# Reordering the destination one-hot construction on ScalarE in the edge-counting stage (`dst_hots` in `counts_and_x1`)

A Trainium2 kernel in raw Bass, reviewed for correctness before it was run.

## The reference

~~~python
import numpy as np
import jax
import jax.numpy as jnp
def _softmax(x, axis=-1):
    return jax.nn.softmax(x, axis=axis)
def _gelu(x):
    return jax.nn.gelu(x, approximate=True)
def _silu(x):
    return jax.nn.silu(x)
def _sigmoid(x):
    return jax.nn.sigmoid(x)
def _layernorm(x, axis=-1, eps=1e-05):
    m = jnp.mean(x, axis=axis, keepdims=True)
    v = jnp.var(x, axis=axis, keepdims=True)
    return (x - m) / jnp.sqrt(v + eps)
def _scatter_add(tgt, idx, src, axis=0):
    return tgt.at[idx].add(src)
def _segment_sum(src, seg, n):
    return jax.ops.segment_sum(src, seg, n)
kernel_name = 'mk_gnn_resnorm_d2_gnn_r8_9e4f00'
def setup_inputs(seed: int=0):
    np.random.seed(seed)
    _w = jnp.asarray
    def _rec_inputs():
        import jax
        import jax.numpy as jnp
        _gk = jax.random.key(seed)
        x = -0.0001126 + 1 * jax.random.normal(jax.random.fold_in(_gk, 1), (1250, 768), jnp.float32)
        src = jax.random.randint(jax.random.fold_in(_gk, 2), (20000,), 0, 1250, jnp.int32)
        dst = jax.random.randint(jax.random.fold_in(_gk, 3), (20000,), 0, 1250, jnp.int32)
        _o = jnp.argsort(dst, stable=True)
        src = src[_o]
        dst = dst[_o]
        edge_weight1 = -0.00472126 + 0.997171 * jax.random.normal(jax.random.fold_in(_gk, 13), (20000, 1), jnp.float32)
        return (x, src, dst, edge_weight1)
    x, src, dst, edge_weight1 = _rec_inputs()
    def _L0_gnn_setup():
        import jax, jax.numpy as jnp
        import numpy as np
        N, E, D, H, C = (1250, 12500, 768, 4, 192)
        NEG_SLOPE = 0.2
        def gat_conv(x, src, dst, W, a_src, a_dst, b):
            h = (x @ W).reshape(N, H, C)
            as_n = (h * a_src).sum(-1)
            ad_n = (h * a_dst).sum(-1)
            e = jax.nn.leaky_relu(as_n[src] + ad_n[dst], NEG_SLOPE)
            m = jax.ops.segment_max(e, dst, num_segments=N)
            p = jnp.exp(e - m[dst])
            s = jax.ops.segment_sum(p, dst, num_segments=N)
            alpha = p / (s[dst] + 1e-16)
            out = jax.ops.segment_sum(alpha[:, :, None] * h[src], dst, num_segments=N)
            return out.reshape(N, H * C) + b
        key = jax.random.key(seed)
        ks = jax.random.split(key, 16)
        w = lambda k, shape: jax.random.normal(k, shape, dtype=jnp.float32) * 0.02
        inp = {}
        inp['x'] = jax.random.normal(ks[0], (N, D), dtype=jnp.float32)
        inp['edge_index'] = jax.random.randint(ks[1], (2, E), 0, N, dtype=jnp.int32)
        inp['batch'] = jnp.zeros((N,), dtype=jnp.int32)
        inp['edge_attr'] = jax.random.normal(ks[2], (E, 1), dtype=jnp.float32)
        inp['W_ah'] = w(ks[3], (D, D))
        inp['b_ah'] = jnp.zeros((D,), jnp.float32)
        for i in range(3):
            inp[f'W{i}'] = w(ks[4 + 3 * i], (D, H * C))
            inp[f'a_src{i}'] = w(ks[5 + 3 * i], (H, C))
            inp[f'a_dst{i}'] = w(ks[6 + 3 * i], (H, C))
            inp[f'b{i}'] = jnp.zeros((H * C,), jnp.float32)
        inp['W_out'] = w(ks[13], (3 * D, D))
        inp['b_out'] = jnp.zeros((D,), jnp.float32)
        return inp
    _L0_gnn_all = _L0_gnn_setup()
    _L0_gnn_in = {k: v for k, v in _L0_gnn_all.items() if k in ('W_ah', 'b_ah', 'W0', 'a_src0', 'a_dst0', 'b0', 'W1', 'a_src1', 'a_dst1', 'b1', 'W2', 'a_src2', 'a_dst2', 'b2', 'W_out', 'b_out')}
    del _L0_gnn_all
    def _L1_gnn_setup():
        import jax, jax.numpy as jnp
        import numpy as np
        N_NODES = 1250
        N_EDGES = 10000
        IN_DIM, HID, OUT_DIM, HEADS = (768, 512, 768, 4)
        NEG_SLOPE = 0.2
        def _gat_layer(x, src, dst, W, a_src, a_dst, b, heads, d_out, concat):
            N = x.shape[0]
            h = (x @ W).reshape(N, heads, d_out)
            as_n = jnp.einsum('nhd,hd->nh', h, a_src)
            ad_n = jnp.einsum('nhd,hd->nh', h, a_dst)
            e = jax.nn.leaky_relu(as_n[src] + ad_n[dst], NEG_SLOPE)
            e_max = jax.lax.stop_gradient(jax.ops.segment_max(e, dst, num_segments=N))
            ex = jnp.exp(e - e_max[dst])
            denom = jax.ops.segment_sum(ex, dst, num_segments=N)
            alpha = ex / (denom[dst] + 1e-16)
            msg = alpha[:, :, None] * h[src]
            out = jax.ops.segment_sum(msg, dst, num_segments=N)
            out = out.reshape(N, heads * d_out) if concat else out.mean(axis=1)
            return out + b
        key = jax.random.key(seed)
        ks = jax.random.split(key, 10)
        g = 0.05
        return {'x': jax.random.normal(ks[0], (N_NODES, IN_DIM), jnp.float32), 'edge_index': jax.random.randint(ks[1], (2, N_EDGES), 0, N_NODES, jnp.int64), 'W1': jax.random.normal(ks[2], (IN_DIM, HEADS * HID), jnp.float32) * g, 'a1_src': jax.random.normal(ks[3], (HEADS, HID), jnp.float32) * g, 'a1_dst': jax.random.normal(ks[4], (HEADS, HID), jnp.float32) * g, 'b1': jnp.zeros((HEADS * HID,), jnp.float32), 'W2': jax.random.normal(ks[5], (HEADS * HID, OUT_DIM), jnp.float32) * g, 'a2_src': jax.random.normal(ks[6], (1, OUT_DIM), jnp.float32) * g, 'a2_dst': jax.random.normal(ks[7], (1, OUT_DIM), jnp.float32) * g, 'b2': jnp.zeros((OUT_DIM,), jnp.float32)}
    _L1_gnn_all = _L1_gnn_setup()
    _L1_gnn_in = {k: v for k, v in _L1_gnn_all.items() if k in ('W1', 'a1_src', 'a1_dst', 'b1', 'W2', 'a2_src', 'a2_dst', 'b2')}
    del _L1_gnn_all
    return {'x': x, 'src': src, 'dst': dst, 'edge_weight1': edge_weight1, 'L0_gnn_W_ah': _L0_gnn_in['W_ah'], 'L0_gnn_b_ah': _L0_gnn_in['b_ah'], 'L0_gnn_W0': _L0_gnn_in['W0'], 'L0_gnn_a_src0': _L0_gnn_in['a_src0'], 'L0_gnn_a_dst0': _L0_gnn_in['a_dst0'], 'L0_gnn_b0': _L0_gnn_in['b0'], 'L0_gnn_W1': _L0_gnn_in['W1'], 'L0_gnn_a_src1': _L0_gnn_in['a_src1'], 'L0_gnn_a_dst1': _L0_gnn_in['a_dst1'], 'L0_gnn_b1': _L0_gnn_in['b1'], 'L0_gnn_W2': _L0_gnn_in['W2'], 'L0_gnn_a_src2': _L0_gnn_in['a_src2'], 'L0_gnn_a_dst2': _L0_gnn_in['a_dst2'], 'L0_gnn_b2': _L0_gnn_in['b2'], 'L0_gnn_W_out': _L0_gnn_in['W_out'], 'L0_gnn_b_out': _L0_gnn_in['b_out'], 'L1_gnn_W1': _L1_gnn_in['W1'], 'L1_gnn_a1_src': _L1_gnn_in['a1_src'], 'L1_gnn_a1_dst': _L1_gnn_in['a1_dst'], 'L1_gnn_b1': _L1_gnn_in['b1'], 'L1_gnn_W2': _L1_gnn_in['W2'], 'L1_gnn_a2_src': _L1_gnn_in['a2_src'], 'L1_gnn_a2_dst': _L1_gnn_in['a2_dst'], 'L1_gnn_b2': _L1_gnn_in['b2']}
def reference(x, src, dst, edge_weight1, L0_gnn_W_ah, L0_gnn_b_ah, L0_gnn_W0, L0_gnn_a_src0, L0_gnn_a_dst0, L0_gnn_b0, L0_gnn_W1, L0_gnn_a_src1, L0_gnn_a_dst1, L0_gnn_b1, L0_gnn_W2, L0_gnn_a_src2, L0_gnn_a_dst2, L0_gnn_b2, L0_gnn_W_out, L0_gnn_b_out, L1_gnn_W1, L1_gnn_a1_src, L1_gnn_a1_dst, L1_gnn_b1, L1_gnn_W2, L1_gnn_a2_src, L1_gnn_a2_dst, L1_gnn_b2):
    import jax
    import jax.numpy as jnp
    def _L0_gnn_ref(x, edge_index, batch, edge_attr, W_ah, b_ah, W0, a_src0, a_dst0, b0, W1, a_src1, a_dst1, b1, W2, a_src2, a_dst2, b2, W_out, b_out):
        import jax, jax.numpy as jnp
        import numpy as np
        N, E, D, H, C = (1250, 12500, 768, 4, 192)
        NEG_SLOPE = 0.2
        def gat_conv(x, src, dst, W, a_src, a_dst, b):
            h = (x @ W).reshape(N, H, C)
            as_n = (h * a_src).sum(-1)
            ad_n = (h * a_dst).sum(-1)
            e = jax.nn.leaky_relu(as_n[src] + ad_n[dst], NEG_SLOPE)
            m = jax.ops.segment_max(e, dst, num_segments=N)
            p = jnp.exp(e - m[dst])
            s = jax.ops.segment_sum(p, dst, num_segments=N)
            alpha = p / (s[dst] + 1e-16)
            out = jax.ops.segment_sum(alpha[:, :, None] * h[src], dst, num_segments=N)
            return out.reshape(N, H * C) + b
        loops = jnp.arange(N, dtype=edge_index.dtype)
        src = jnp.concatenate([edge_index[0], loops])
        dst = jnp.concatenate([edge_index[1], loops])
        x1 = jax.nn.relu(x @ W_ah + b_ah)
        xs = [jax.nn.relu(gat_conv(x1, src, dst, W, a_s, a_d, b)) for W, a_s, a_d, b in ((W0, a_src0, a_dst0, b0), (W1, a_src1, a_dst1, b1), (W2, a_src2, a_dst2, b2))]
        node_emb = jnp.concatenate(xs, axis=1)
        return jax.nn.relu(node_emb @ W_out + b_out)
    def _L1_gnn_ref(x, edge_index, W1, a1_src, a1_dst, b1, W2, a2_src, a2_dst, b2):
        import jax, jax.numpy as jnp
        import numpy as np
        N_NODES = 1250
        N_EDGES = 10000
        IN_DIM, HID, OUT_DIM, HEADS = (768, 512, 768, 4)
        NEG_SLOPE = 0.2
        def _gat_layer(x, src, dst, W, a_src, a_dst, b, heads, d_out, concat):
            N = x.shape[0]
            h = (x @ W).reshape(N, heads, d_out)
            as_n = jnp.einsum('nhd,hd->nh', h, a_src)
            ad_n = jnp.einsum('nhd,hd->nh', h, a_dst)
            e = jax.nn.leaky_relu(as_n[src] + ad_n[dst], NEG_SLOPE)
            e_max = jax.lax.stop_gradient(jax.ops.segment_max(e, dst, num_segments=N))
            ex = jnp.exp(e - e_max[dst])
            denom = jax.ops.segment_sum(ex, dst, num_segments=N)
            alpha = ex / (denom[dst] + 1e-16)
            msg = alpha[:, :, None] * h[src]
            out = jax.ops.segment_sum(msg, dst, num_segments=N)
            out = out.reshape(N, heads * d_out) if concat else out.mean(axis=1)
            return out + b
        N = x.shape[0]
        loops = jnp.arange(N, dtype=edge_index.dtype)
        src = jnp.concatenate([edge_index[0], loops])
        dst = jnp.concatenate([edge_index[1], loops])
        h = _gat_layer(x, src, dst, W1, a1_src, a1_dst, b1, HEADS, HID, True)
        h = jax.nn.elu(h)
        out = _gat_layer(h, src, dst, W2, a2_src, a2_dst, b2, 1, OUT_DIM, False)
        return out
    edge_index = jnp.stack([src, dst])
    batch0 = jnp.zeros((1250,), jnp.int32)
    x = _layernorm(x + _L0_gnn_ref(x, edge_index, batch0, edge_weight1, L0_gnn_W_ah, L0_gnn_b_ah, L0_gnn_W0, L0_gnn_a_src0, L0_gnn_a_dst0, L0_gnn_b0, L0_gnn_W1, L0_gnn_a_src1, L0_gnn_a_dst1, L0_gnn_b1, L0_gnn_W2, L0_gnn_a_src2, L0_gnn_a_dst2, L0_gnn_b2, L0_gnn_W_out, L0_gnn_b_out), axis=-1)
    x = _layernorm(x + _L1_gnn_ref(x, edge_index, L1_gnn_W1, L1_gnn_a1_src, L1_gnn_a1_dst, L1_gnn_b1, L1_gnn_W2, L1_gnn_a2_src, L1_gnn_a2_dst, L1_gnn_b2), axis=-1)
    return x
_drawn_inputs = setup_inputs
def setup_inputs(seed=0):
    import zlib
    import numpy as np
    out = dict(_drawn_inputs(seed))
    spreads = {'L0_gnn_b_ah': (0.0, 0.298),
     'L0_gnn_b0': (0.0, 0.1),
     'L0_gnn_b1': (0.0, 0.1),
     'L0_gnn_b2': (0.0, 0.1),
     'L0_gnn_b_out': (0.0, 0.1),
     'L1_gnn_b1': (0.0, 0.1),
     'L1_gnn_b2': (0.0, 0.1)}
    factors = {'L0_gnn_a_src0': 64.0,
     'L0_gnn_a_dst0': 64.0,
     'L0_gnn_a_src1': 64.0,
     'L0_gnn_a_dst1': 64.0,
     'L0_gnn_a_src2': 64.0,
     'L0_gnn_a_dst2': 64.0}
    for name, (base, spread) in spreads.items():
        noise = np.random.default_rng([zlib.crc32(name.encode()), seed]).standard_normal(out[name].shape)
        drawn = base * np.exp(spread * noise) if base else spread * noise
        out[name] = jnp.asarray(drawn.astype(out[name].dtype))
    for name, factor in factors.items():
        out[name] = (out[name] * factor).astype(out[name].dtype)
    return out
~~~

## The kernel before

This version passed the check below.

Parts that the change does not touch are left out, as marked.

~~~python
import concourse.bass as bass
from concourse import mybir
from contextlib import ExitStack
F32 = mybir.dt.float32
F32R = mybir.dt.float32r
BF16 = mybir.dt.bfloat16
U16 = mybir.dt.uint16
I16 = mybir.dt.int16
I32 = mybir.dt.int32
ALU = mybir.AluOpType
ACT = mybir.ActivationFunctionType
AX = mybir.AxisListType
N = 1250
D = 768
E = 20000
T = 125
NT = N // T
KD = D // 128
RUN = 4
ER = E // (RUN * T)
SLOPE = 0.2
EPS = 1e-5
NO_EDGE = -3e38
H0, C0 = 4, 192
CONVS = 3
PAIR = 2 * C0
# ... lines 27 to 29 left out
DH = N // 2
NH = NT // 2
K1 = H1 * C1 // 128
KO = CONVS * D // 128
class Core:
# ... lines 35 to 37 left out
    def tools(self, ctx):
        nc, n = self.nc, self.stages
        self.stages += 1
        sb = lambda name, shape, dt: ctx.enter_context(nc.sbuf_tensor(f"{name}_{n}", shape, dt))
        pb = lambda name, shape: ctx.enter_context(nc.psum_tensor(f"{name}_{n}", shape, F32))
        sems = []
        def sem(name):
            sems.append(nc.alloc_semaphore(f"{name}_{n}"))
# ... lines 46 to 57 left out
waits_done = [None]
def dma_in_two(eng, out, in_, sem):
    for rows in (slice(0, 112), slice(112, T)):
        eng.dma_start(out[rows], in_[rows]).then_inc(sem, 16)
class Chain:
    def __init__(self, eng, sem):
        self.eng, self.sem, self.n = eng, sem, 0
    def __call__(self, ins):
        self.n += 1
        ins.then_inc(self.sem, 1)
        self.eng.wait_ge(self.sem, self.n)
def counts_and_x1(nc, core, src, dst, x, w_ah, b_ah, w_gat, a_gat):
    ident, CT, G, x1T = core.ident, core.CT, core.G, core.x1T
    BT = 2 * T
    NB = NT // 2
    CH = [(0, 418), (418, 416), (834, 416)]
    with ExitStack() as ctx:
        sb, pb, sem = core.tools(ctx)
        dst_ends = sb("dst_ends", [ER, 2], F32)
        ends_row = sb("ends_row", [128, 2, ER], F32)
        edge_col = sb("edge_col", [T, 2, RUN, 2 * ER], F32)
        spare = CT[0:1, :, :].rearrange("p t n -> p (t n)")[:, 0:2 * 5 * NT * ER].bitcast(F32) \
            .rearrange("p (a t e) -> p a t e", a=5, t=NT)
        meets, meets_b, meets_c = (spare[:, i] for i in range(3))
        tile_lo, run_no = (spare[:, i].bitcast(I32) for i in (3, 4))
        range_f = sb("range_f", [1, 3, NT], F32)
        ones_row = sb("ones_row", [1, NT], F32)
        range_i = sb("range_i", [1, 3, NT], I32)
        node_no = sb("node_no", [T, N], I16)
        src_hot = sb("src_hot", [T, RUN, N], BF16)
        dst_hot = sb("dst_hot", [T, RUN, T], BF16)
        apart = sb("dst_apart", [T, RUN, T], BF16)
        one_col = sb("one_col", [T, 1], F32)
        band = sb("band", [T, 2 * N - T], BF16)
        ident_b = sb("ident_b", [T, T], BF16)
        zeros_b = sb("zeros_b", [T, T], BF16)
        count_row = sb("count_row", [T, N], F32)
        edge_f = count_row[0:ER, 0:2 * RUN * T].rearrange("p (a e) -> p a e", a=2)
        w_raw = core.G_room[:, NT - 3:NT, :].rearrange("p t n -> p (t n)")[:, 0:4 * D].bitcast(F32).rearrange("p (a d) -> p a d", a=2)
        w_hi = sb("w_hi", [128, KD, D], F32R)
        w_lo = sb("w_lo", [128, KD, D], F32R)
        bias = sb("bias_ah", [128, KD], F32)
        x_in = sb("x_in", [T, 2, D], F32)
        xT_hi = sb("xT_hi", [128, KD, BT], F32R)
        xT_lo = sb("xT_lo", [128, KD, BT], F32R)
        x1_f = sb("x1_f", [128, 2, 2 * BT], F32)
        edge_i = x1_f[0:ER].rearrange("p a n -> p (a n)")[:, 0:2 * RUN * T].bitcast(I32).rearrange("p (a e) -> p a e", a=2)
        p_count = pb("p_count", [T, 3, 512])
        p_turn = pb("p_turn", [128, 3, 512])
        p_x = pb("p_x", [128, 2, 512])
        edges_in = sem("edges_in")
        w_in = [sem(f"w_in{i}") for i in range(2)]
        bias_in = sem("bias_in")
        consts = sem("consts")
        steps = sem("steps")
        edges_turned = sem("edges_turned")
        cols_ready = sem("cols_ready")
        ranges_ready = sem("ranges_ready")
        hot_ready = sem("hot_ready")
        hot_free = sem("hot_free")
        one_set = sem("one_set")
        dst_apart = sem("dst_apart")
        dst_ready = sem("dst_ready")
        counted = sem("counted")
        row_staged = sem("row_staged")
        mask_done = sem("mask_done")
        row_turned = sem("row_turned")
        ct_done = sem("ct_done")
        w_split = sem("w_split")
        x_loaded = sem("x_loaded")
        x_turned = sem("x_turned")
        xhi_done = sem("xhi_done")
        xlo_done = sem("xlo_done")
        x1_summed = sem("x1_summed")
        x1_relu = sem("x1_relu")
        x1_hi_done = sem("x1_hi_done")
        x1_lo_done = sem("x1_lo_done")
        weighed = ScoreWeights(nc, sb, sem, "wa0_by", 1, PAIR, 3, CONVS * H0 // 2 * KD, KD, 2)
        block = ctx.enter_context(nc.Block())
        @block.sync
        def _(sp):
            sp.dma_start(edge_i[:, 0, :], src.rearrange("(p e) -> p e", e=RUN * T)).then_inc(edges_in, 16)
            sp.dma_start(edge_i[:, 1, :], dst.rearrange("(p e) -> p e", e=RUN * T)).then_inc(edges_in, 16)
            dma_in_two(sp, x_in[:], rows_of(x)[:, 0:2, :], x_loaded)
            sp.dma_start(bias[:], b_ah).then_inc(bias_in, 16)
            for k in range(KD):
                if k >= 2:
                    sp.wait_ge(w_split, 2 * (k - 1))
                sp.dma_start(w_raw[:, k % 2, :], w_ah[k * 128:(k + 1) * 128, :]).then_inc(w_in[k % 2], 16)
            for b in range(1, NB):
                sp.wait_ge(x_turned, 3 * b)
                dma_in_two(sp, x_in[:], rows_of(x)[:, 2 * b:2 * b + 2, :], x_loaded)
        @block.gpsimd
        def _(pool):
            pool.iota(node_no[:], [[1, N]], base=0, channel_multiplier=0).then_inc(consts, 1)
            pool.iota(tile_lo, [[T, NT], [0, ER]], base=0, channel_multiplier=0).then_inc(consts, 1)
            pool.iota(run_no, [[0, NT], [1, ER]], base=0, channel_multiplier=0).then_inc(consts, 1)
            for m in (band, ident_b, zeros_b):
                pool.memset(m[:], 0.0).then_inc(consts, 1)
            pool.wait_ge(consts, 6)
            pool.affine_select(out=ident_b[:], in_=ident_b[:], compare_op=ALU.not_equal, fill=1.0, base=0,
                               pattern=[[-1, T]], channel_multiplier=1).then_inc(consts, 1)
            pool.affine_select(out=band[:], in_=band[:], compare_op=ALU.not_equal, fill=1.0, base=N - T,
                               pattern=[[-1, 2 * N - T]], channel_multiplier=1).then_inc(consts, 1)
            pool.memset(one_col[:], 1.0).then_inc(one_set, 1)
            for k in range(KD):
                pool.wait_ge(w_in[k % 2], 16 * (k // 2 + 1))
                pool.tensor_copy(w_hi[:, k, :], w_raw[:, k % 2, :]).then_inc(w_split, 1)
                pool.wait_ge(w_split, 2 * k + 1)
                pool.tensor_tensor(w_lo[:, k, :], w_raw[:, k % 2, :], w_hi[:, k, :].bitcast(F32),
                                   ALU.subtract).then_inc(w_split, 1)
            weighed.loads(pool, lambda n: w_gat[n // KD, n % KD * 128:(n % KD + 1) * 128, :].rearrange("p (u c) -> p u c", u=1),
                          lambda g: a_gat[g:g + 1].rearrange("o a c -> o (a c)").broadcast_to([128, 2 * PAIR]))
        @block.vector
        def _(dve):
            v = nc.vector
            step = Chain(dve, steps)
            dve.wait_ge(edges_in, 32)
            step(v.tensor_copy(edge_f, edge_i))
            step(v.tensor_reduce(out=dst_ends[:, 0:1], in_=edge_f[:, 1, :], axis=AX.X, op=ALU.min))
            step(v.tensor_reduce(out=dst_ends[:, 1:2], in_=edge_f[:, 1, :], axis=AX.X, op=ALU.max))
            dve.wait_ge(edges_turned, 1)
            v.tensor_copy(edge_col[:, :, :, 0:ER],
                          p_turn[0:T, 0, 0:2 * RUN * ER].rearrange("p (a b c) -> p a b c", a=2, b=RUN)).then_inc(cols_ready, 1)
            step(v.tensor_copy(ends_row[:], p_turn[:, 1, 0:2 * ER].rearrange("p (a c) -> p a c", a=2)))
            dve.wait_ge(consts, 3)
            least = ends_row[0:1, 0:1, :].broadcast_to([1, NT, ER])
            most = ends_row[0:1, 1:2, :].broadcast_to([1, NT, ER])
            step(v.tensor_tensor(meets, most, tile_lo, ALU.is_ge))
            step(v.scalar_tensor_tensor(meets_b, tile_lo, float(T), least, ALU.add, ALU.is_gt))
            step(v.tensor_tensor(meets, meets, meets_b, ALU.mult))
            step(v.scalar_tensor_tensor(meets_b, run_no, float(-ER), meets, ALU.add, ALU.mult))
            step(v.scalar_tensor_tensor(meets_c, run_no, 1.0, meets, ALU.add, ALU.mult))
            step(v.tensor_reduce(out=range_f[:, 0, :], in_=meets_b, axis=AX.X, op=ALU.min))
            step(v.tensor_reduce(out=range_f[:, 1, :], in_=meets_c, axis=AX.X, op=ALU.max))
            step(v.tensor_scalar(range_f[:, 0, :], range_f[:, 0, :], float(ER), float(ER - 1), ALU.add, ALU.min))
            step(v.tensor_tensor(range_f[:, 1, :], range_f[:, 1, :], range_f[:, 0, :], ALU.subtract))
            step(v.tensor_scalar(range_f[:, 1, :], range_f[:, 1, :], 1.0, None, ALU.max))
            step(v.memset(ones_row[:], 1.0))
            step(v.tensor_tensor_scan(range_f[:, 2, :], ones_row[:], range_f[:, 1, :], 0.0, ALU.mult, ALU.add))
            step(v.tensor_tensor(range_f[:, 2, :], range_f[:, 2, :], range_f[:, 1, :], ALU.subtract))
            v.tensor_copy(range_i[:], range_f[:]).then_inc(ranges_ready, 1)
            dve.wait_ge(ranges_ready, 1)
            dve.wait_ge(cols_ready, 1)
            def one_hots(t):
                first = dve.value_load(range_i[0:1, 0, bass.ds(t, 1)], min_val=0, max_val=ER - 1)
                count = dve.value_load(range_i[0:1, 1, bass.ds(t, 1)], min_val=1, max_val=ER)
                before = dve.value_load(range_i[0:1, 2, bass.ds(t, 1)], min_val=0, max_val=ER * NT)
                with dve.Fori(0, count) as j:
                    for h in range(RUN):
                        dve.wait_ge(hot_free, (before + j) * RUN + (h + 1))
                        at = bass.ds(first + j, 1)
                        v.tensor_scalar(src_hot[:, h, :], node_no[:], edge_col[:, 0, h, at], None, ALU.is_equal).then_inc(hot_ready, 1)
            def mask(t):
                dve.wait_ge(row_staged, t + 1)
                v.tensor_scalar(G[:, bass.ds(t, 1), :], count_row[:].rearrange("p (o n) -> p o n", o=1),
                                0.0, NO_EDGE, ALU.is_equal, ALU.mult).then_inc(mask_done, 1)
            def score_weights(t):
                for n in range(weighed.chunks * t // NT, weighed.chunks * (t + 1) // NT):
                    weighed.reduce(dve, n, lambda kind, j: core.wa0[:, n % KD, kind, n // KD * 2 + j:n // KD * 2 + j + 1])
            def rest_of_x(b, g):
                dve.wait_ge(xhi_done, b * 3 + (g + 1))
                v.tensor_tensor(xT_lo[:, 2 * g:2 * g + 2, :],
                                p_x[:, g % 2, 0:2 * BT].rearrange("p (k n) -> p k n", k=2),
                                xT_hi[:, 2 * g:2 * g + 2, :].bitcast(F32), ALU.subtract).then_inc(xlo_done, 1)
            def rest_of_x1(b, g):
                dve.wait_ge(x1_hi_done, b * 3 + (g + 1))
                at = bass.ds(b * BT, BT)
                v.tensor_tensor(x1T[1][:, 2 * g:2 * g + 2, at],
                                x1_f[:, g % 2, :].rearrange("p (k n) -> p k n", k=2),
                                x1T[0][:, 2 * g:2 * g + 2, at].bitcast(F32), ALU.subtract).then_inc(x1_lo_done, 1)
            rest_of_x(0, 0)
            for b in range(NB):
                one_hots(b * 2)
                rest_of_x(b, 1)
                rest_of_x(b, 2)
                score_weights(2 * b)
                mask(b * 2)
                rest_of_x1(b, 0)
                one_hots(b * 2 + 1)
                score_weights(2 * b + 1)
                mask(b * 2 + 1)
                rest_of_x1(b, 1)
                rest_of_x1(b, 2)
                if b + 1 < NB:
                    rest_of_x(b + 1, 0)
        @block.scalar
        def _(act):
            nc.scalar.sem_inc(mask_done, 1)
            act.wait_ge(bias_in, 16)
            act.wait_ge(one_set, 1)
            act.wait_ge(cols_ready, 1)
            act.wait_ge(ranges_ready, 1)
            def dst_hots(t):
                first = act.value_load(range_i[0:1, 0, bass.ds(t, 1)], min_val=0, max_val=ER - 1)
                count = act.value_load(range_i[0:1, 1, bass.ds(t, 1)], min_val=1, max_val=ER)
                before = act.value_load(range_i[0:1, 2, bass.ds(t, 1)], min_val=0, max_val=ER * NT)
                with act.Fori(0, count) as j:
                    at = bass.ds(first + j, 1)
                    for h in range(RUN):
                        act.wait_ge(hot_free, (before + j) * RUN + (h + 1))
                        nc.scalar.activation(apart[:, h, :], node_no[:, bass.ds(t * T, T)], ACT.Square,
                                             bias=edge_col[:, 1, h, at], scale=-1.0).then_inc(dst_apart, 1)
                        act.wait_ge(dst_apart, (before + j) * RUN + (h + 1))
                        nc.scalar.activation(dst_hot[:, h, :], apart[:, h, :], ACT.Relu, bias=one_col[:], scale=-1.0).then_inc(dst_ready, 1)
            def stage_row(t):
                act.wait_ge(counted, t + 1)
                act.wait_ge(mask_done, t + 1)
                act.wait_ge(row_turned, t * 3 + 1)
                for i, (a, w) in enumerate(CH):
                    last = nc.scalar.activation(count_row[:, a:a + w], p_count[:, i, 0:w], ACT.Copy)
                last.then_inc(row_staged, 1)
            def keep_turned(t):
                for i in range(3):
                    k = 4 if i < 2 else 2
                    act.wait_ge(row_turned, t * 3 + (i + 2))
                    nc.scalar.activation(CT[:, 4 * i:4 * i + k, bass.ds(t * T, T)],
                                         p_turn[0:T, i, 0:k * T].rearrange("p (k q) -> p k q", q=T),
                                         ACT.Copy).then_inc(ct_done, 1)
            def round_x(b, g):
                act.wait_ge(x_turned, b * 3 + (g + 1))
                nc.scalar.activation(xT_hi[:, 2 * g:2 * g + 2, :],
                                     p_x[:, g % 2, 0:2 * BT].rearrange("p (k n) -> p k n", k=2),
                                     ACT.Copy).then_inc(xhi_done, 1)
            def keep_x1(b, g):
                act.wait_ge(x1_summed, b * 3 + (g + 1))
                if g == 0 and b:
                    act.wait_ge(x1_lo_done, b * 3)
                if g == 2:
                    act.wait_ge(x1_lo_done, b * 3 + 1)
                if g == 1 and b:
                    act.wait_ge(x1_lo_done, b * 3 - 1)
                for m in range(2):
                    last = nc.scalar.activation(x1_f[:, g % 2, m * BT:(m + 1) * BT], p_x[:, (g + 1) % 2, m * BT:(m + 1) * BT],
                                                ACT.Relu, bias=bias[:, 2 * g + m:2 * g + m + 1])
                last.then_inc(x1_relu, 1)
                act.wait_ge(x1_relu, b * 3 + (g + 1))
                nc.scalar.activation(x1T[0][:, 2 * g:2 * g + 2, bass.ds(b * BT, BT)],
                                     x1_f[:, g % 2, :].rearrange("p (k n) -> p k n", k=2),
                                     ACT.Copy).then_inc(x1_hi_done, 1)
            round_x(0, 0)
            round_x(0, 1)
            for b in range(NB):
                dst_hots(b * 2)
                round_x(b, 2)
                stage_row(b * 2)
                keep_x1(b, 0)
                keep_turned(b * 2)
                dst_hots(b * 2 + 1)
                stage_row(b * 2 + 1)
                keep_x1(b, 1)
                keep_x1(b, 2)
                if b + 1 < NB:
                    round_x(b + 1, 0)
                keep_turned(b * 2 + 1)
                if b + 1 < NB:
                    round_x(b + 1, 1)
        @block.tensor
        def _(pe):
            pe.wait_ge(core.ident_ready, 2)
            pe.wait_ge(steps, 3)
            for a in range(2):
                for h in range(RUN):
                    nc.tensor.transpose(p_turn[0:T, 0, (RUN * a + h) * ER:(RUN * a + h + 1) * ER],
                                        edge_f[:, a, h * T:h * T + T], ident[0:ER, 0:ER])
            for a in range(2):
                last = nc.tensor.transpose(p_turn[:, 1, a * ER:(a + 1) * ER],
                                           dst_ends[:, a:a + 1].broadcast_to([ER, 128]), ident[0:ER, 0:ER])
            last.then_inc(edges_turned, 1)
            nc.tensor.sem_inc(hot_free, RUN)
            nc.tensor.sem_inc(row_turned, 1)
            pe.wait_ge(consts, 8)
            pe.wait_ge(ranges_ready, 1)
            nc.tensor.sem_inc(ct_done, 1)
            def count(t):
                count_ = pe.value_load(range_i[0:1, 1, bass.ds(t, 1)], min_val=1, max_val=ER)
                before = pe.value_load(range_i[0:1, 2, bass.ds(t, 1)], min_val=0, max_val=ER * NT)
                for i, (a, w) in enumerate(CH):
                    nc.tensor.matmul(p_count[:, i, 0:w], ident_b[:], band[:, bass.ds(t * -T + (N - T + a), w)],
                                     start=True, stop=False, skip_group_check=True)
                with pe.Fori(0, count_) as j:
                    for h in range(RUN):
                        pe.wait_ge(hot_ready, (before + j) * RUN + (h + 1))
                        pe.wait_ge(dst_ready, (before + j) * RUN + (h + 1))
                        for i, (a, w) in enumerate(CH):
                            last = nc.tensor.matmul(p_count[:, i, 0:w], dst_hot[:, h, :], src_hot[:, h, a:a + w],
                                                    start=False, stop=False, skip_group_check=True)
                        last.then_inc(hot_free, 1)
                nc.tensor.matmul(p_count[:, 0, 0:2], zeros_b[:], src_hot[:, 0, 0:2], start=False, stop=True,
                                 skip_group_check=True).then_inc(counted, 1)
            def turn_row(t):
                pe.wait_ge(row_staged, t + 1)
                pe.wait_ge(ct_done, t * 3 + 1)
                for i in range(3):
                    for k in range(4 if i < 2 else 2):
                        q = 4 * i + k
                        last = nc.tensor.transpose(p_turn[0:T, i, k * T:k * T + T], count_row[:, q * T:q * T + T],
                                                   ident[0:T, 0:T])
                    last.then_inc(row_turned, 1)
            def turn_x(b, g):
                if g == 0:
                    pe.wait_ge(x_loaded, 32 * (b + 1))
                    if b:
                        pe.wait_ge(x1_relu, 3 * b - 1)
                elif g == 1:
                    if b:
                        pe.wait_ge(x1_relu, 3 * b)
                else:
                    pe.wait_ge(xlo_done, 3 * b + 1)
                for k in (2 * g, 2 * g + 1):
                    for i in range(2):
                        last = nc.tensor.transpose(p_x[:, g % 2, (k % 2) * BT + i * T:(k % 2) * BT + (i + 1) * T],
                                                   x_in[:, i, k * 128:(k + 1) * 128], ident[0:T, 0:T])
                last.then_inc(x_turned, 1)
            def x1_piece(b, g, m):
                if m == 0:
                    if g < 2:
                        pe.wait_ge(xlo_done, 3 * b + (g + 2))
                    else:
                        pe.wait_ge(x1_relu, 3 * b + 1)
                for k in range(KD):
                    if g == 0 and m == 0 and k == 4:
                        pe.wait_ge(xlo_done, 3 * b + 3)
                    for n, (wp, xp) in enumerate(((w_hi, xT_hi), (w_hi, xT_lo), (w_lo, xT_hi))):
                        last = nc.tensor.matmul(p_x[:, (g + 1) % 2, m * BT:(m + 1) * BT],
                                                wp[:, k, (2 * g + m) * 128:(2 * g + m + 1) * 128], xp[:, k, :],
                                                start=(m == 0 and k == 0 and n == 0),
                                                stop=(k == KD - 1 and n == 2), skip_group_check=True)
                if m:
                    last.then_inc(x1_summed, 1)
            turn_x(0, 0)
            turn_x(0, 1)
            for b in range(NB):
                count(2 * b)
                turn_x(b, 2)
                if b == 0:
                    pe.wait_ge(w_split, 2 * KD)
                x1_piece(b, 0, 0)
                x1_piece(b, 0, 1)
                x1_piece(b, 1, 0)
                turn_row(2 * b)
                count(2 * b + 1)
                x1_piece(b, 1, 1)
                x1_piece(b, 2, 0)
                x1_piece(b, 2, 1)
                if b + 1 < NB:
                    turn_x(b + 1, 0)
                turn_row(2 * b + 1)
                if b + 1 < NB:
                    turn_x(b + 1, 1)
class ScoreWeights:
    def __init__(self, nc, sb, sem, name, units, width, ring, chunks, per_vector, heads, slots=2):
        self.nc, self.units, self.width, self.ring, self.chunks = nc, units, width, ring, chunks
        self.per_vector, self.heads, self.name = per_vector, heads, name
        self.vectors = chunks // per_vector
        self.slots = min(slots, self.vectors)
        self.w = sb(f"{name}_w", [128, ring, units, width], F32)
        self.a = sb(f"{name}_a", [128, self.slots, units, 2, width], F32)
        self.junk = sb(f"{name}_junk", [128, 2, units, width // heads], BF16)
        self.w_in = [sem(f"{name}_w_in{i}") for i in range(ring)]
        self.a_in = [sem(f"{name}_a_in{i}") for i in range(self.slots)]
        self.summed = sem(f"{name}_summed")
    def loads(self, pool, rows, vector):
        each = 2 * self.heads
        for n in range(self.chunks):
            g = n // self.per_vector
            if n % self.per_vector == 0:
                if g >= self.slots:
                    pool.wait_ge(self.summed, (g - self.slots + 1) * self.per_vector * each)
                pool.dma_start(self.a[:, g % self.slots].rearrange("p u a c -> p (u a c)"), vector(g)
                               ).then_inc(self.a_in[g % self.slots], 16)
            if n >= self.ring:
                pool.wait_ge(self.summed, (n - self.ring + 1) * each)
            pool.dma_start(self.w[:, n % self.ring], rows(n)).then_inc(self.w_in[n % self.ring], 16)
    def reduce(self, dve, n, out):
        g, cw, each = n // self.per_vector, self.width // self.heads, 2 * self.heads
        if n % self.per_vector == 0:
            dve.wait_ge(self.a_in[g % self.slots], 16 * (g // self.slots + 1))
        dve.wait_ge(self.w_in[n % self.ring], 16 * (n // self.ring + 1))
        for j in range(self.heads):
            for kind in range(2):
                i = n * each + 2 * j + kind
                if i >= 2:
                    dve.wait_ge(self.summed, i - 1)
                cols = slice(j * cw, (j + 1) * cw)
                self.nc.vector.tensor_tensor_reduce(out=self.junk[:, i % 2], in0=self.w[:, n % self.ring, :, cols],
                                                    in1=self.a[:, g % self.slots, :, kind, cols], scale=1.0, scalar=0.0,
                                                    op0=ALU.mult, op1=ALU.add, accum_out=out(kind, j)).then_inc(self.summed, 1)
def project(nc, core, xT, w, wa, h_rows, score_rows, width, col_src, u_col, v_col):
    iters = w.shape[0] // 2
    heads = wa.shape[3]
    per = heads // (2 * iters) or 1
    cw = width // per
    hw = h_rows.shape[2]
    R = 2 * heads
    HG = 4
    GROUPS = heads // HG
    CH = [(0, 418), (418, 416), (834, 416)]
    ident, G = core.ident, core.G
    with ExitStack() as ctx:
        sb, pb, sem = core.tools(ctx)
        w_raw = sb("pw_raw", [128, 2, KD, width], F32)
        w_hi = sb("pw_hi", [128, 2, KD, width], F32R)
        w_lo = sb("pw_lo", [128, 2, KD, width], F32R)
        wa_hi = sb("wa_hi", [128, KD, R], F32R)
# ... lines 463 to 653 left out
def aggregate_layer0(nc, core, h_rows, col_src, bias, turned_rows, w2, a2):
    ident, CT = core.ident, core.CT
    ITERS = CONVS * H0 // 2
    STEPS = 2 * NT
    BANKS = 5
    CW = PAIR // 128
    RING = 4
# ... lines 661 to 829 left out
def project_layer1(nc, core, xT, w, wa, h_rows, score_rows, col_src, u_col, v_col, room):
    ident, G = core.ident, core.G
    UNITS = w.shape[0]
    heads = wa.shape[3]
    R = 2 * heads
    CH = [(0, 418), (418, 416), (834, 416)]
    TILES = UNITS * NT
    MAX_FROM = 12
    UV_AT = MAX_FROM + heads * NT
# ... lines 839 to 1010 left out
def aggregate_layer1(nc, core, h_rows, col_src, bias, turned_rows):
    CT = core.CT
    THIRDS = [(0, 418), (418, 416), (834, 416)]
    W = 418
    CW = C1 // 128
    STEPS = 3 * NT
    STEPS_ALL = H1 * STEPS
    ENDS = 3 * H1
    RING = 6
    PER = CW + 1
    with ExitStack() as ctx:
# ... lines 1022 to 1201 left out
        def _(pe):
            pe.wait_ge(ones_set, 2)
            def bank_is_free(n, c):
                before = n * PER + c - 8
                if before >= 0:
                    m, pos = divmod(before, PER)
                    if pos < CW:
                        pe.wait_ge(left, m * CW + pos + 1)
# ... lines 1210 to 1241 left out
def from_turned(nc, core, turned_rows, K, w, out_rows, x=None, bias=None, stats=None, w1=None, a1=None, wa2=None, score_rows=None,
                col_src=None):
    ident, G = core.ident, core.G
    CW = D // 2
    PARTS = 6 if K % 3 == 0 else 8
    KP, KH = K // PARTS, K // 2
    PARTS_WITH = ((0,), range(1, PARTS // 2 + 1), range(PARTS // 2 + 1, PARTS))
# ... lines 1249 to 1472 left out
def normalize(nc, core, y, stats, to_dram, xT=None):
    ident = core.ident
    with ExitStack() as ctx:
# ... lines 1476 to 1495 left out
        HT = NH
        LN_STEPS = 6
# ... lines 1498 to 1557 left out
def aggregate_last(nc, core, h2, col_src, bias, x2_dram, y2, stats):
    CT = core.CT
    PIECE = D // 3
    STEPS = 2 * NT
    RING = 4
    ORDER = tuple(reversed(range(NH)))
    OPENS = (12, 14, 9, 10, 6, 3, 4, 0)
# ... lines 1565 to 1698 left out
def gnn_two_layers(nc, src, dst, x, w_ah, b_ah, w_gat0, a_gat0, b_gat0, w_out, b_out, w1, a1, b1, w2, a2, b2, out):
    dram = lambda name, shape: nc.dram_tensor(name, shape, F32, kind="Internal").ap()
# ... lines 1701 to 1747 left out
def kernel(**inputs):
# ... lines 1749 to 1769 left out
    args = [nc.dram_tensor(k, v.shape, _mybir.dt.from_np(v.dtype), kind="ExternalInput").ap() for k, v in arrays.items()]
    out = nc.dram_tensor("out", (N, D), F32, kind="ExternalOutput").ap()
# ... lines 1772 to 1774 left out
~~~

## The change

For each row of edges, ScalarE builds four destination one-hots as `Relu(1 - (dst - node)^2)` in two activations, with `apart` holding the squares. The earlier form ran Square, wait, Relu once per run, so every Relu waited out the latency of the Square just before it, and every Square waited for TensorE to release a slot. The new form issues all four Squares first and the four Relus after them. The `hot_free` wait now stands only in front of the write of `dst_hot`, the buffer TensorE reads, so the squares can run ahead of the matmuls.

~~~diff
--- before.py
+++ after.py
@@ -254,12 +254,13 @@
                 before = act.value_load(range_i[0:1, 2, bass.ds(t, 1)], min_val=0, max_val=ER * NT)
                 with act.Fori(0, count) as j:
                     at = bass.ds(first + j, 1)
                     for h in range(RUN):
-                        act.wait_ge(hot_free, (before + j) * RUN + (h + 1))
                         nc.scalar.activation(apart[:, h, :], node_no[:, bass.ds(t * T, T)], ACT.Square,
                                              bias=edge_col[:, 1, h, at], scale=-1.0).then_inc(dst_apart, 1)
+                    for h in range(RUN):
                         act.wait_ge(dst_apart, (before + j) * RUN + (h + 1))
+                        act.wait_ge(hot_free, (before + j) * RUN + (h + 1))
                         nc.scalar.activation(dst_hot[:, h, :], apart[:, h, :], ACT.Relu, bias=one_col[:], scale=-1.0).then_inc(dst_ready, 1)
             def stage_row(t):
                 act.wait_ge(counted, t + 1)
                 act.wait_ge(mask_done, t + 1)
~~~

## The check

The check is the build for the chip, then a run in the instruction-level simulator with its race detector on. The run must end, and the outputs must be finite and agree with the reference within bounds. The ways it can end:

A. it passes
B. a data race: two accesses to the same memory (SBUF, PSUM or DRAM) that nothing orders, a PSUM bank conflict among them
C. a semaphore race: a wait that different increments can meet, or an increment or clear that is not ordered with a wait and can change what the wait sees
D. deadlock or hang: instructions wait on each other for ever, whether the build finds the cycle, the simulator stops, or the run times out
E. NaN or inf turns up in an output or on the way
F. wrong values: finite, but they differ from the reference by more than the check allows
G. a read of memory that was never written or still holds another tile's data, or an access out of bounds
H. the build refuses the kernel: no space, an operand or instruction that the hardware rules do not allow, or a check of the builder such as low-precision accumulation
I. the chip stops the program with an error

## The review, before the run

Only the ScalarE loop changes. The buffers concerned are `apart` and `dst_hot`; the semaphores are `dst_apart`, `dst_ready` and `hot_free`.

**`dst_hot`.** ScalarE's Relu writes it and TensorE reads it. `act.wait_ge(hot_free, (before + j) * RUN + (h + 1))` still precedes each Relu. With the initial `sem_inc(hot_free, RUN)`, it means that matmul (j-1, h) has finished. TensorE still waits on `dst_ready`. Safe.

**`apart`, read after write.** Trip j adds four to `dst_apart`. Relu h waits for `(before + j) * RUN + (h + 1)`, exactly the increment of Square h. Up to four increments are now outstanding, but all come from one in-order engine, so each value has one meaning. Safe.

**`apart`, write after write.** Square (j+1, h) follows the wait that saw Square (j, h) complete. Safe.

**`apart`, write after read.** Relu (j, h) reads `apart[:, h, :]`, and Square (j+1, h) overwrites it.
- Before the change, the Square waited for `hot_free >= (before + j + 1) * RUN + (h + 1)`. That required matmul (j, h), which had itself waited for Relu (j, h) through `dst_ready`. The read was therefore known to be complete.
- Now no wait stands before the Squares. ScalarE's latest `hot_free` wait is the one before Relu (j, 3), which proves only matmul (j-1, 3) and so only the Relus of trip j-1.
- In tile 0, trip 0 asks for at most `hot_free >= 4`, which the initial increment meets alone. Square (1, 0) can issue with no Relu of trip 0 known complete. ScalarE never waits on `dst_ready`.
- The loop does take several trips. There are 20000 edges in rows of 500 and ten node tiles, so about 2000 edges, or four to six rows, per tile.

Across tiles the pair is ordered: `stage_row` waits on `counted`, which follows every matmul of the tile. The gap is inside the `Fori` only.

What remains is issue order on one engine. The Trainium skill's PSUM page calls the ScalarE queue strict FIFO, and three other activations lie between the pair, so the values would probably be right. Its ScalarE page also says that back-to-back ACTIVATEs overlap, so issue order is not completion.

Whether the detector accepts issue order for a write after a read is the open question. The kernel's own habits suggest it does not. `ScoreWeights.reduce` rings the never-read `junk` over two slots and waits for `summed` before reuse on one engine. `x1_f` reuse is covered by `x1_lo_done`. The old serial code gave `apart` four slots released through `hot_free`, though one would do if program order sufficed. No visible same-engine reuse in this stage's SBUF buffers goes without a semaphore.

**Deadlock.** Squares wait for nothing from TensorE. Relu h needs matmul (j-1, h), which needs only older Relus and `hot_ready`. No cycle.

**Inputs of Square.** `node_no` is ordered by `one_set`: Pool waits for `consts >= 6` before that memset. `edge_col` is ordered by `cols_ready`. Neither relied on the moved wait.

**PSUM.** `p_count` and its banks are untouched; `counted`, `row_staged` and `mask_done` keep their counts.

**Numerics, shapes, build.** The activations, operands, dtypes and tile sizes are the same. Node differences are integers, so a square is 0 or at least 1 and the Relu gives exactly 1 or 0. No new memory is allocated.

The least trusted place is the unguarded Square at the top of each trip after the first. `act.wait_ge(dst_ready, (before + j) * RUN)` before the Squares would close it.

Chances: A 0.38, B 0.56, C 0.02, D 0.01, E 0.005, F 0.01, G 0.005, H 0.005, I 0.005.

Forecast: B.

## The result

The version failed with a data race.

~~~text
RaceCondition: Single-core race (core 0)
WRITE(dst_apart_2) without proper synchronization with prior op READ(dst_apart_2) which is Activation instruction #7, but this WRITE is only synchronized with Activation instructions through #6.
Prior Instruction I-1515 : ACT Activation wait:S[hot_free_2]>=R[Activation_tmp_1511] out=[dt.bfloat16@dst_hot_2_set:[[500, 125], [1, 125]]] in=[dt.bfloat16@dst_apart_2_set:[[500, 125], [1, 125]], dt.float32@one_col_2_set:[[1, 125], [1, 1]], -1, 0] func=ActivationFunctionType.Relu  update:S[dst_ready_2]++1
Current Instruction I-1485 : ACT Activation out=[dt.bfloat16@dst_apart_2_set:[[500, 125], [1, 125]]] in=[dt.int16@node_no_2_set:[[1250, 125], [1, 125]], dt.float32@edge_col_2_set:R[Activation_tmp_1483][[640, 125], [1, 1]], -1, 0] func=ActivationFunctionType.Square  update:S[dst_apart_2]++1
~~~

## The repair

A later version passed the same check. Against the failing version:

~~~diff
--- before.py
+++ after.py
@@ -239,28 +239,30 @@
                 mask(b * 2 + 1)
                 rest_of_x1(b, 1)
                 rest_of_x1(b, 2)
                 if b + 1 < NB:
                     rest_of_x(b + 1, 0)
         @block.scalar
         def _(act):
             nc.scalar.sem_inc(mask_done, 1)
             act.wait_ge(bias_in, 16)
+            nc.scalar.sem_inc(dst_ready, RUN)
             act.wait_ge(one_set, 1)
             act.wait_ge(cols_ready, 1)
             act.wait_ge(ranges_ready, 1)
             def dst_hots(t):
                 first = act.value_load(range_i[0:1, 0, bass.ds(t, 1)], min_val=0, max_val=ER - 1)
                 count = act.value_load(range_i[0:1, 1, bass.ds(t, 1)], min_val=1, max_val=ER)
                 before = act.value_load(range_i[0:1, 2, bass.ds(t, 1)], min_val=0, max_val=ER * NT)
                 with act.Fori(0, count) as j:
                     at = bass.ds(first + j, 1)
                     for h in range(RUN):
+                        act.wait_ge(dst_ready, (before + j) * RUN + (h + 1))
                         nc.scalar.activation(apart[:, h, :], node_no[:, bass.ds(t * T, T)], ACT.Square,
                                              bias=edge_col[:, 1, h, at], scale=-1.0).then_inc(dst_apart, 1)
                     for h in range(RUN):
                         act.wait_ge(dst_apart, (before + j) * RUN + (h + 1))
                         act.wait_ge(hot_free, (before + j) * RUN + (h + 1))
                         nc.scalar.activation(dst_hot[:, h, :], apart[:, h, :], ACT.Relu, bias=one_col[:], scale=-1.0).then_inc(dst_ready, 1)
             def stage_row(t):
                 act.wait_ge(counted, t + 1)
                 act.wait_ge(mask_done, t + 1)
@@ -333,19 +335,19 @@
             def count(t):
                 count_ = pe.value_load(range_i[0:1, 1, bass.ds(t, 1)], min_val=1, max_val=ER)
                 before = pe.value_load(range_i[0:1, 2, bass.ds(t, 1)], min_val=0, max_val=ER * NT)
                 for i, (a, w) in enumerate(CH):
                     nc.tensor.matmul(p_count[:, i, 0:w], ident_b[:], band[:, bass.ds(t * -T + (N - T + a), w)],
                                      start=True, stop=False, skip_group_check=True)
                 with pe.Fori(0, count_) as j:
                     for h in range(RUN):
                         pe.wait_ge(hot_ready, (before + j) * RUN + (h + 1))
-                        pe.wait_ge(dst_ready, (before + j) * RUN + (h + 1))
+                        pe.wait_ge(dst_ready, (before + j) * RUN + (h + 1 + RUN))
                         for i, (a, w) in enumerate(CH):
                             last = nc.tensor.matmul(p_count[:, i, 0:w], dst_hot[:, h, :], src_hot[:, h, a:a + w],
                                                     start=False, stop=False, skip_group_check=True)
                         last.then_inc(hot_free, 1)
                 nc.tensor.matmul(p_count[:, 0, 0:2], zeros_b[:], src_hot[:, 0, 0:2], start=False, stop=True,
                                  skip_group_check=True).then_inc(counted, 1)
             def turn_row(t):
                 pe.wait_ge(row_staged, t + 1)
                 pe.wait_ge(ct_done, t * 3 + 1)
~~~

## Which parts matter

Each of these was run through the same check:

- only the part of the repair at lines 248 to 248 (from `act.wait_ge(one_set, 1)`) of the failing version: read memory that it had not written, or went out of bounds ("RuntimeError: Attempt to read data for sbuf tensor dst_hot_2 (id: 27) accessed memory that's uninitialized")
- only the part of the repair at lines 258 to 258 (from `nc.scalar.activation(apart[:, h, :], node_no[:, bass.ds(t * T, T)], AC`) of the failing version: deadlocked ("DeadlockException: Deadlock detected! / simulate(): machine quiescent with 11 timeline(s) still parked — deadlock: /   core 0 I-129: parked on SemWait { wait: SyncWait { sync_type: semaphore, id: 135, ant_name: Some("wa0_by_summed_2"), wait_mode: sem_ge_imm, wait_value: Some(4), wait_reg: None }, receive_overhead_ns: 8 }")
- only the part of the repair at lines 342 to 342 (from `pe.wait_ge(dst_ready, (before + j) * RUN + (h + 1))`) of the failing version: failed with a data race, as before
- the repair without its part at lines 248 to 248 (from `act.wait_ge(one_set, 1)`) of the failing version: deadlocked ("DeadlockException: Deadlock detected! / simulate(): machine quiescent with 11 timeline(s) still parked — deadlock: /   core 0 I-129: parked on SemWait { wait: SyncWait { sync_type: semaphore, id: 135, ant_name: Some("wa0_by_summed_2"), wait_mode: sem_ge_imm, wait_value: Some(4), wait_reg: None }, receive_overhead_ns: 8 }")
- the repair without its part at lines 258 to 258 (from `nc.scalar.activation(apart[:, h, :], node_no[:, bass.ds(t * T, T)], AC`) of the failing version: failed with a data race, as before
- the repair without its part at lines 342 to 342 (from `pe.wait_ge(dst_ready, (before + j) * RUN + (h + 1))`) of the failing version: read memory that it had not written, or went out of bounds ("RuntimeError: Attempt to read data for sbuf tensor dst_hot_2 (id: 27) accessed memory that's uninitialized")

## Why

**The fault.** `apart` has one slot per `h`, and each trip of `act.Fori(0, count)` uses all four again. Relu (j, h) reads `apart[:, h, :]`; Square (j+1, h) writes it. The old line `act.wait_ge(hot_free, (before + j) * RUN + (h + 1))` in front of the Square ordered this pair, although it reads like a guard for `dst_hot`.

`hot_free` starts at `RUN` = 4. In trip j+1 the old wait therefore needed matmul (j, h), which had waited on `dst_ready` for Relu (j, h).

The change moves that wait below the Squares. When Square (j+1, 0) issues, the strongest waits ScalarE has passed are those in front of Relu (j, 3):
- `dst_apart` at `(before + j) * RUN + 4` proves the Squares of trip j.
- `hot_free` at the same value proves, after the seed of 4, only the matmuls of trip j-1, hence the Relus of trip j-1.

No Relu of trip j is known complete. The detector does not take issue order between two activations on ScalarE as completion.

**The message.** The prior READ is a Relu, the current WRITE a Square, both on `dst_apart_2`. If the count takes this stage's activations from 1, `round_x(0, 0)` and `round_x(0, 1)` are #1 and #2, the first Squares #3 to #6, and Relu (0, 0) #7. "Only synchronized … through #6" is then Square (0, 3), whose completion was the last one waited for, and the write is Square (1, 0). The start of the numbering and the slot offset are not printed, so this is a fit.

**The repair.** The line that removes the race is `act.wait_ge(dst_ready, (before + j) * RUN + (h + 1))` before each Square. With the seed, Square (j, h) waits for Relu (j-1, h), through that Relu's own completion increment. This is a real ordering edge on the slot in question, so it cures the race. The repair without this line raced as before.

The other two lines do not order `apart`; they make the new wait's numbers consistent:
- `nc.scalar.sem_inc(dst_ready, RUN)` lets the first trip pass. Without it, the Square's wait comes first in code order, and the Relu that would increment `dst_ready` stands below it on the same engine. The wait for 1 can never be met. Both runs with the wait and without the seed deadlocked. The printed wait on `wa0_by_summed_2` for 4 is a follower: Pool waits there before loading chunk 3, and VectorE cannot reach `score_weights(0)`, because the second trip of `one_hots(0)` waits for a `hot_free` increment from TensorE, whose first one-hot matmul waits on `dst_ready`; past that, `rest_of_x(0, 2)` needs `round_x(0, 2)`, which ScalarE issues after `dst_hots(0)`.
- `+ RUN` on TensorE's wait offsets the seed. Without it, the first waits for 1 to 4 are met by the seed alone, and TensorE can read a `dst_hot` slot before the Relu that writes it. Both runs with the seed and without the offset ended in the read of uninitialised `dst_hot_2`.

The offset alone still raced. By the counts it would also hang later, since TensorE would want a fifth Relu that itself needs a first matmul; the run stopped at the race.

A smaller repair would be one `act.wait_ge(dst_ready, (before + j) * RUN)` above the Squares, with no seed or offset. It waits for all four Relus of the trip before rather than one slot at a time. Not run.

**Not settled.** No run shows whether the failing version's values would have been right.

## On a chip

Probably no harm: the Trainium skill's "TensorE: Matmul & The Clock Gate" page calls the ScalarE queue strict FIFO, and the code puts three other activations between a Relu's read and the Square that overwrites its slot. Nothing shown measures a same-engine write after read on ScalarE, so this is inference.

## The review in hindsight

The review forecast B and named the access pair the tool reported. The deciding step was asking what the moved wait had proved for `apart` as well as for `dst_hot`: "The read was therefore known to be complete." It then found that the latest remaining wait "proves only matmul (j-1, 3) and so only the Relus of trip j-1". It also closed the tile boundary through `counted` and placed the gap inside the `Fori`, as the counts require.

The one open point was whether the detector accepts issue order on one engine for this pair. The review argued from the kernel's other buffers, `junk` and `x1_f`, that it does not, and the message confirmed that. The 0.38 left on A reflects that question and not a missed line.

Its suggested wait uses the same semaphore as the line that cured the race, once above the Squares instead of before each one. Its form without the seed was not run.

## What to carry to other kernels

When a wait moves past an instruction, list every buffer that instruction reads or writes and ask what the wait proved for each. A wait that looks like a guard for one buffer may be the only release of another, through a chain across engines. This detector does not take issue order between two activations on ScalarE for the end of a read, so their reuse of a scratch slot in a loop needs a completion wait or an explicit drain. When a semaphore is seeded to let a first trip pass, check every other wait on it against the seed and shift those that count real completions; here, with the new wait in place, leaving out the seed deadlocked and leaving out the shift read unwritten memory.
